# A change to a kernel

A Trainium2 kernel in raw Bass. Each change is traced through the code before it is run; then its result is given, and at the end why.

## The inputs

From the reference program:

~~~python
kernel_name = 'mk_adaln_d2_jaxref_r8_3ce3ea'
~~~

The reference program's inputs, by name, type and shape:

~~~text
L0_attn_x: float32 [16, 256, 128]
L0_attn_Wq: float32 [128, 128]
L0_attn_bq: float32 [128]
L0_attn_Wk: float32 [128, 128]
L0_attn_bk: float32 [128]
L0_attn_Wv: float32 [128, 128]
L0_attn_bv: float32 [128]
L0_attn_Wpos: float32 [128, 128]
L0_attn_Wout: float32 [128, 128]
L0_attn_bout: float32 [128]
L0_attn_u_bias: float32 [16, 8]
L0_attn_v_bias: float32 [16, 8]
L0_attn_ln_gamma: float32 [128]
L0_attn_ln_beta: float32 [128]
L0_ffn_router_w: float32 [8, 128]
L0_ffn_w_gate: float32 [8, 256, 128]
L0_ffn_w_up: float32 [8, 256, 128]
L0_ffn_w_down: float32 [8, 128, 256]
L0_c: float32 [16, 128]
L0_wmod: float32 [128, 768]
L1_attn_wq: float32 [128, 128]
L1_attn_bq: float32 [128]
L1_attn_wk: float32 [128, 128]
L1_attn_bk: float32 [128]
L1_attn_wv: float32 [128, 128]
L1_attn_bv: float32 [128]
L1_attn_wo: float32 [128, 128]
L1_attn_bo: float32 [128]
L1_ffn_w_gate: float32 [352, 128]
L1_ffn_w_up: float32 [352, 128]
L1_ffn_w_down: float32 [128, 352]
L1_c: float32 [16, 128]
L1_wmod: float32 [128, 768]
~~~

## The kernel

This version passes the check below. Parts that the changes do not touch are left out, as marked.

~~~python
import itertools
from contextlib import ExitStack
import numpy as np
import concourse.bass as bass
from concourse import mybir
F32 = mybir.dt.float32
F16 = mybir.dt.float16
I32 = mybir.dt.int32
ALU = mybir.AluOpType
ACT = mybir.ActivationFunctionType
AX_X = mybir.AxisListType.X
B, T, D = 16, 256, 128
H, DH = 16, 8
N = B * T
NT = N // 128
PAIRS = NT // 2
IL = 128 // B
HID, E = 256, 8
FF = 352
# ... lines 20 to 30 stand in the diff
    div = np.exp(np.arange(0, D, 2, dtype=np.float32) * np.float32(-np.log(10000.0) / D))
    ang = (pos * div).astype(np.float32)
    near = np.stack([np.sin(ang), np.cos(ang)], -1).reshape(T, D)
    far = np.stack([np.sin(-ang), np.cos(-ang)], -1).reshape(T, D)
    c[:, C_POS:C_POS + NPOS] = np.concatenate([near[::-1], far[1:]], 0).T
# ... lines 36 to 41 stand in the diff
        self.eng, self.sem, self.n, self.base = eng, sem, 0, 0
    def __call__(self, ins):
        self.n += 1
        ins.then_inc(self.sem, 1)
        self.eng.wait_ge(self.sem, self.base + self.n)
class Later:
    def __init__(self, eng, sem):
        self.eng, self.sem, self.n = eng, sem, 0
# ... lines 50 to 52 left out
    def wait(self):
        self.eng.wait_ge(self.sem, self.n)
def adaln_program(nc, a, out):
    consts = nc.inline_tensor(shape_constants(), name="shape_constants").ap()
    khi_d = nc.dram_tensor("keys_high", [128, N], F16, kind="Internal").ap()
    k4_d = nc.dram_tensor("keys_strips", [H, 4, 3, DH, 1024], F16, kind="Internal").ap()
    qv_d = nc.dram_tensor("queries_position", [H, 2, DH, N], F16, kind="Internal").ap()
    qu_d = nc.dram_tensor("queries_content", [H, 2, DH, N], F16, kind="Internal").ap()
    qvb_d = nc.dram_tensor("queries_position_batched", [128, N], F16, kind="Internal").ap()
    pos_d = nc.dram_tensor("positions_split", [H, 3, DH, 512], F16, kind="Internal").ap()
    den_d = nc.dram_tensor("sums", [2, N], F32, kind="Internal").ap()
    rec_d = nc.dram_tensor("inverse_sums", [2, N], F32, kind="Internal").ap()
    outer = ExitStack()
    def sb(name, shape, dt, ctx):
        return ctx.enter_context(nc.sbuf_tensor(name, shape, dt))
    def sem(name):
        return outer.enter_context(nc.semaphore(name))
    with outer:
        R1 = sb("R1", [128, N], F32, outer)
        R2 = sb("R2", [128, NT, D], F32, outer)
        CON = sb("CON", [128, C_TOT], F32, outer)
        MOD = [sb(f"MOD{l}", [128, 6, D], F32, outer) for l in range(2)]
        LNS = sb("LNS", [128, D], F32, outer)
        VEC3 = sb("VEC3", [128, 3], F32, outer)
# ... lines 77 to 79 left out
        XX = sb("XX", [128, 4 * N], F16, outer)
        YY = sb("YY", [128, 4 * N], F16, outer)
        RN = sb("RN", [E, 128], F32, outer)
        RT2 = sb("RT2", [128, 2, E], F16, outer)
        banks = [PS[:, i, :] for i in range(8)]
        XP, XC = ([XX[:, (2 * i + j) * N:(2 * i + j + 1) * N] for j in range(2)] for i in range(2))
        YP, YC = ([YY[:, (2 * i + j) * N // 2:(2 * i + j + 1) * N // 2] for j in range(2)] for i in range(2))
        WGN, WUN, WDN = (YY[:, N * i:N * i + N].bitcast(F32).rearrange("p (k d) -> p k d", k=16) for i in range(3))
# ... lines 88 to 93 stand in the diff
        BY_BATCH = R1[:, :].rearrange("p (b i) -> p b i", b=B)
        NUM = R1[:, :].rearrange("p (b q s a) -> p q s a b", q=8, s=4, a=8)
        at = ExitStack()
        REG = sb("REG", [128, 12288], F32, at)
        COL = sb("COL", [128, 8], F32, at)
        CTR = sb("CTR", [128, 2, 128], F32, at)
        BVR = sb("BVR", [128, 128], F32, at)
        BOUT = sb("BOUT", [128, 128], F32, at)
        WQT, WKT, WPT, WVT, WOT = (sb(n, [128, 128], F32, at) for n in ("WQT", "WKT", "WPT", "WVT", "WOT"))
        NQB = sb("NQB", [128, N], F16, at)
        PT = sb("PT", [128, 2, 512], F16, at)
        KC = [sb(f"KC{j}", [128, 4, T], F16, at) for j in range(2)]
        TB = [sb(f"TB{j}", [128, 320], F16, at) for j in range(2)]
        TM = [sb(f"TM{j}", [128, 288], F16, at) for j in range(2)]
# ... lines 108 to 113 stand in the diff
        EV = [REG[:, 8192 + 1024 * j:8192 + 1024 * j + 1024] for j in range(2)]
        RB = [REG[:, 10240 + 1024 * j:10240 + 1024 * j + 1024] for j in range(2)]
        NAT = [REG[:, 2048 * j:2048 * j + 2048].bitcast(F16) for j in range(6)]
        OB = [REG[:, 11264 + 512 * j:11264 + 512 * j + 512] for j in range(2)]
        TMP = [REG[:, 10240 + 512 * j:10240 + 512 * j + 512] for j in range(2)]
        VB = V[:, 0:B * 2 * H * VW].rearrange("p (b j h e) -> p b j h e", b=B, j=2, e=VW)
# ... lines 120 to 122 left out
        at.close()
        mo = ExitStack()
        HN1 = sb("HN1", [128, NT, D], F32, mo)
        XH = sb("XH", [128, 2, N], F16, mo)
# ... lines 127 to 173 left out
        ld_con, ld_pos, ld_w, ld_col = (sem(s) for s in ("ld_con", "ld_pos", "ld_w", "ld_col"))
# ... lines 175 to 178 left out
        khi_first, k_first, khi_out, k_out, qvb_out, qv_out, qu_out, pos_out, ones_set, w_low, hb_done, hi_done, x_high, f_round, l_tr, l_ev, root_done, centred, scale_done, mod_ready, bias_done, o_mul, l_mul = (sem(s) for s in ("khi_first", "k_first", "khi_out", "k_out", "qvb_out", "qv_out", "qu_out", "pos_out", "ones_set", "w_low", "hb_done", "hi_done", "x_high", "f_round", "l_tr", "l_ev", "root_done", "centred", "scale_done", "mod_ready", "bias_done", "o_mul", "l_mul"))
# ... lines 180 to 187 left out
        proj, high_done, stage, v_mm, v_done = (sem(s) for s in ("proj", "high_done", "stage", "v_mm", "v_done"))
        zeroed = sem("zeroed")
        x_in = [sem(f"x_in{p}") for p in range(2)]
        y_in = [sem(f"y_in{p}") for p in range(2)]
        max_mm, max_done, neg_ready = (sem(s) for s in ("max_mm", "max_done", "neg_ready"))
# ... lines 193 to 203 left out
            "l_q", "l_ex", "l_qd", "l_kv", "l_kvd", "l_kk", "l_kkd"))
        l_nd, l_ndd, l_o, l_od = (sem(s) for s in ("l_nd", "l_ndd", "l_o", "l_od"))
        f_w, f_tr, f_ev, f_gu, f_sg, f_h, f_ht, f_hv, f_y, f_out = (sem(s) for s in (
# ... lines 207 to 213 stand in the diff
        out_tok = out.rearrange("b (n l) d -> l b n d", l=IL)
        def projection(c):
            kind, chunk = (1, c) if c < 4 else (0, c - 4) if c < 12 else (1, c - 8) if c < 16 else (2, c - 16)
            return kind, chunk, banks[c % 6]
        def natural(c, part):
            kind, chunk, bank = projection(c)
            to = NAT[2 * kind + part][:, 512 * chunk:512 * chunk + 512]
            if kind == 1:
                return to.rearrange("p (i b) -> p i b", b=B), bank.rearrange("p (b i) -> p i b", b=B)
            return to, bank
        NORMS = ((1, 0), (1, 1), (1, 2), (2, 0), (1, 3), (2, 1), (2, 2), (2, 3))
        def turn(norm, q):
            return NORMS.index((norm, q)) + 1 if norm < 3 else 8 + 4 * (norm - 3) + q + 1
        FEATURES = [("q", c) for c in range(6)] + [("k", u) for u in range(8)] + [("q", 6), ("q", 7)] + [("k", u) for u in range(8, 16)]
        def feature(kind, n):
# ... lines 229 to 244 stand in the diff
        def _(sp):
            sp.dma_start(CON[:, C_BD:], consts[:, C_BD:]).then_inc(ld_con, 16)
            for l in range(2):
                sp.dma_start(CTR[0:16, l, :], a[f"L{l}_c"]).then_inc(ld_c, 16)
            def quarter(q):
                for l in range(IL):
                    sp.dma_start(R2[B * l:B * (l + 1), 8 * q:8 * q + 8, :], x_tok[l][:, 8 * q:8 * q + 8]).then_inc(ld_x[q], 16)
# ... lines 252 to 256 left out
            for i, w in enumerate(("Wq", "Wk", "Wv", "Wpos", "Wout")):
                sp.dma_start(WN[:, i, :], a["L0_attn_" + w]).then_inc(ld_w, 16)
            quarter(3)
            for i, v in enumerate(("bq", "bk", "u_bias", "v_bias", "ln_gamma", "ln_beta")):
                src = a["L0_attn_" + v]
                src = src.rearrange("(p o) -> p o", o=1) if len(src.shape) == 1 else \
                    src.rearrange("h (d o) -> (h d) o", o=1)
                sp.dma_start(COL[:, i:i + 1], src).then_inc(ld_col, 16)
            sp.dma_start(CON[:, :C_BD], consts[:, :C_BD]).then_inc(ld_pos, 16)
            for dst, v in ((BVR, "bv"), (BOUT, "bout")):
                sp.dma_start(dst[:, :], a["L0_attn_" + v].partition_broadcast(128)).then_inc(ld_col, 16)
            def positions(h):
                p = h % 2
                src = pos_d[h]
                window = bass.AP(src.tensor, src.offset, [[64, 4], [512, 3 * DH], [1, 319]])
                sp.dma_start(TB[p][0:96, 0:319], window).then_inc(x_in[p], 16)
            def maximum_positions(h):
                p = h % 2
                src = pos_d[h, 0]
                window = bass.AP(src.tensor, src.offset, [[32, 8], [512, DH], [1, 287]])
                for half in range(2):
                    sp.dma_start(TM[p][64 * half:64 * half + 64, 0:287], window).then_inc(y_in[p], 16)
            def key_operands(h):
                sp.dma_start(KC[h % 2][0:96, :, :].rearrange("p c j -> p (c j)"),
                             k4_d[h].rearrange("w k d x -> (w k d) x")).then_inc(x_in[h % 2], 16)
            def maximum_keys(h):
                sp.dma_start(KM[h % 2][:, :], khi_d[DH * h:DH * h + DH, :].rearrange("d (n j) -> n d j", n=B))\
                    .then_inc(y_in[h % 2], 16)
            def first_position_queries(h):
                p, rows = h % 2, slice(DH * h, DH * h + DH)
                for j in range(4):
                    cols = slice(1024 * (3 - j), 1024 * (3 - j) + 1024)
# ... lines 289 to 301 stand in the diff
                for j in range(4):
                    cols = slice(1024 * (3 - j), 1024 * (3 - j) + 1024)
                    sp.dma_start(XP[p][24 * j:24 * j + 16, cols], both[:, cols]).then_inc(x_in[p], 16)
                    sp.dma_start(XP[p][24 * j + 16:24 * j + 24, cols], high[:, cols]).then_inc(x_in[p], 16)
                both, high = qu_d[h].rearrange("k d x -> (k d) x"), qu_d[h, 0]
                for w in range(4):
                    cols = slice(1024 * w, 1024 * w + 1024)
                    sp.dma_start(XC[p][24 * w:24 * w + 16, cols], both[:, cols]).then_inc(x_in[p], 16)
                    sp.dma_start(XC[p][24 * w + 16:24 * w + 24, cols], high[:, cols]).then_inc(x_in[p], 16)
            sp.wait_ge(prep_done, 4)
# ... lines 312 to 341 stand in the diff
            for h in range(1, H):
                if h == 1:
# ... lines 344 to 354 stand in the diff
                    score_queries(h + 1)
            sp.wait_ge(max_mm, 8 * H)
            sp.dma_start(WGN[:, :, :], a["L0_ffn_w_gate"].rearrange("e (c p) d -> p (e c) d", p=128)).then_inc(ld_moe, 16)
# ... lines 358 to 361 left out
            for i, w in enumerate(("wq", "wk", "wv", "wo")):
# ... lines 363 to 368 left out
            sp.wait_ge(ev_done, H)
            sp.wait_ge(den_in, 16 * (H - 2))
            sp.dma_start(den_d[p].rearrange("(g x) -> g x", g=4), EV[p][DH:128:32, :]).then_inc(t_den_out, 16)
            sp.wait_ge(t_den_out, 16)
            sp.wait_ge(rec_out, 16 * (H - 2))
            sp.dma_start(RC[p][:, :], den_d[p].rearrange("(p x) -> p x", p=128)).then_inc(t_den_in, 16)
            sp.wait_ge(rec_ready, H)
            sp.wait_ge(rec_in, 64 * (H - 2))
            sp.dma_start(rec_d[p].rearrange("(p x) -> p x", p=128), RC[p][:, :]).then_inc(t_rec_out, 16)
            sp.wait_ge(t_rec_out, 16)
            sp.wait_ge(norm_done, H - 2)
            for g in range(4):
                sp.dma_start(RB[p][32 * g:32 * g + 32, :],
                             rec_d[p, 1024 * g:1024 * g + 1024].partition_broadcast(32)).then_inc(t_rec_in, 16)
            sp.wait_ge(t_norm, 1)
# ... lines 384 to 390 stand in the diff
                sp.dma_start(FN[:, at0:at0 + 256].rearrange("p (c d) -> p c d", c=2),
                             src[0:256, :].rearrange("(c p) d -> p c d", p=128)).then_inc(ld_ff, 16)
                sp.dma_start(FN[0:96, at0 + 256:at0 + 384], src[256:FF, :]).then_inc(ld_ff, 16)
            sp.dma_start(FN[:, 768:768 + FF], a["L1_ffn_w_down"]).then_inc(ld_ff, 16)
            for c in range(NT // 4 - 1):
                sp.wait_ge(f_out, 2 * c + 2)
                for l in range(IL):
                    sp.dma_start(out_tok[l][:, 4 * c:4 * c + 4, :],
                                 R2[B * l:B * (l + 1), 4 * c:4 * c + 4, :]).then_inc(stored, 16)
            sp.wait_ge(f_out, PAIRS)
            for l in range(IL):
                sp.dma_start(out_tok[l][:, NT - 4:NT - 1, :], R2[B * l:B * (l + 1), NT - 4:NT - 1, :]).then_inc(stored, 16)
            sp.wait_ge(f_out, U)
            for l in range(IL // 2):
                sp.dma_start(out_tok[l][:, NT - 1:, :], R2[B * l:B * (l + 1), NT - 1:, :]).then_inc(stored, 16)
            sp.wait_ge(stored, 16 * IL * (NT // 4) + 16 * IL // 2)
        @block.gpsimd
# ... lines 408 to 419 stand in the diff
                gp.tensor_tensor(LN[:, 2, tiles], LN[:, 1, tiles], LN[:, 5, tiles], ALU.pow).then_inc(root_done, 1)
                gp.wait_ge(root_done, turn(n, q))
                gp.tensor_tensor(LN[:, 3, tiles], LN[:, 0, tiles], LN[:, 2, tiles], ALU.mult).then_inc(rstd_ready, 1)
            def residual_bias(bias, gate, x, done):
                gp.tensor_tensor(bias, bias, gate, ALU.mult).then_inc(bias_done, 1)
                gp.wait_ge(bias_done, done)
                for c in range(8):
                    t = x[:, 4 * c:4 * c + 4, :]
                    last = gp.tensor_tensor(t, t, bias.unsqueeze(1).to_broadcast([128, 4, D]), ALU.add)
                last.then_inc(bias_done, 1)
                gp.wait_ge(bias_done, done + 1)
            def residual(products, x, tmp, done):
                for c in range(8):
                    gp.wait_ge(products, c + 1)
                    gp.tensor_tensor(R2[:, 4 * c:4 * c + 4, :], tmp[c % 2].rearrange("p (n d) -> p n d", n=4),
                                     x[:, 4 * c:4 * c + 4, :], ALU.add).then_inc(done, 1)
            for n, q in NORMS:
                quarter_root(n, q)
# ... lines 438 to 472 stand in the diff
                gp.dma_start(rec_d[p].rearrange("(p x) -> p x", p=128), RC[p][:, :]).then_inc(rec_out, 16)
                gp.wait_ge(rec_out, 16 * (h + 1))
# ... lines 475 to 478 left out
                gp.tensor_tensor(EV[p], EV[p], RB[p], ALU.mult).then_inc(norm_done, 1)
                gp.wait_ge(norm_done, h + 1)
# ... lines 481 to 487 stand in the diff
            gp.wait_ge(max_mm, 8 * H)
            gp.memset(FN, 0.0).then_inc(zeroed, 1)
# ... lines 490 to 510 left out
            def gap_exponential(half):
                gap = M1[2][:, 16 * half:16 * half + 16, 0]
                gp.wait_ge(gap_ready, half + 1)
                gp.tensor_tensor(gap, LN[:, 6, 16 * half:16 * half + 16], gap, ALU.pow).then_inc(cmb, 1)
# ... lines 515 to 547 left out
            def scale_input(q):
                k = slice(BLOCKS * q, BLOCKS * (q + 1))
                gp.wait_ge(x_round, q + 1)
                gp.tensor_tensor(XQ[:, :, :].rearrange("p n (k s) -> p (n k) s", s=16)[:, k],
                                 QS[0][:, :].rearrange("p (k s) -> p k s", s=16)[:, k],
                                 AM[2][:, k].unsqueeze(2).to_broadcast([128, BLOCKS, 16]), ALU.mult).then_inc(h_ready, 2)
            def scale_hidden(m):
# ... lines 555 to 558 left out
                gp.tensor_tensor(q, pair_buffers[v][0][:, 0:blocks],
                                 pair_buffers[v][4][:, 0:blocks].unsqueeze(2).to_broadcast([128, blocks, 16]), ALU.mult).then_inc(f_q, 1)
            def output(m):
# ... lines 562 to 564 left out
                gp.tensor_tensor(y, y, MOD[1][:, 5, :].unsqueeze(1).to_broadcast([128, n, D]), ALU.mult).then_inc(f_yg, 1)
# ... lines 566 to 585 left out
        def _(act):
            A = nc.scalar.activation
            act.wait_ge(pe_prep, 1)
            for l in range(2):
                A(CTR[:, l, 0:16], banks[l][:, 0:16], ACT.Silu).then_inc(act_s, 1)
            def centre_quarter(n, q, src, done):
                act.wait_ge(rstd_ready, turn(n, q))
                for t in range(8 * q, 8 * q + 8):
                    last = A(HN[:, t, :], src[:, t, :], ACT.Identity, bias=LN[:, 3, t:t + 1], scale=LN[:, 2, t:t + 1])
                    if t % 4 == 3:
                        last.then_inc(done, 1)
            def transposed_quarter(q):
                for c in (2 * q, 2 * q + 1):
                    act.wait_ge(t_done, c + 1)
                    A(BY_BATCH[:, :, 32 * c:32 * c + 32], banks[4 + c % 2].rearrange("p (i b) -> p b i", b=B), ACT.Identity,
                      bias=COL[:, 5:6], scale=COL[:, 4:5]).then_inc(t_evac, 1)
            def projected(c):
# ... lines 603 to 610 stand in the diff
                centre_quarter(1, q, R2, centred)
            centre_quarter(2, 0, HN, h_ready)
            act.wait_ge(ld_x[3], 128)
# ... lines 614 to 628 left out
            def shift_row(n, half):
                act.wait_ge(neg_ready, 2 * n + half + 1)
                row = XC[n % 2][96:97, :].rearrange("p (r m c t a) -> p r c t m a", r=2, m=64, c=2, t=2)
# ... lines 632 to 646 stand in the diff
                for u in range(8):
                    jt, up = u // 4, u % 4
                    act.wait_ge(st_mm, 8 * h + u + 1)
                    if up == 0 and h:
                        act.wait_ge(pv_mm, 2 * h + jt - 1)
                    elif u == 0:
                        act.wait_ge(khi_out, 16)
                        act.wait_ge(k_out, 16 * 12)
# ... lines 655 to 670 stand in the diff
                t = banks[4 + c % 2][:, :].rearrange("p (w i) -> p w i", w=4)
                A(W2[w][:, 0, k4, :], t, ACT.Copy, scale=WS).then_inc(m_ev, 1)
            act.wait_ge(m_tr, 13)
            A(RT2[:, 0, :], banks[4][:, 0:E], ACT.Copy, scale=WS).then_inc(m_ev, 1)
            act.wait_ge(num_out, 64 * (H - 1))
            act.wait_ge(t_num_out, 64)
            for c in range(8):
                if c >= 2:
                    act.wait_ge(o_mm, c - 1)
                A(OB[c % 2].rearrange("p (q a b) -> p q a b", q=4, a=8), NUM[:, c % 2::2, c // 2], ACT.Copy).then_inc(o_in, 1)
# ... lines 681 to 686 left out
            def expert_input(c):
                act.wait_ge(t_done, 8 + c + 1)
                A(XH[:, 0, 512 * c:512 * c + 512], banks[6 + c % 2], ACT.Copy).then_inc(t_evac, 1)
# ... lines 690 to 693 left out
            def feed_weights(part):
                act.wait_ge(f_tr, part + 1)
                if part == 0:
                    A(WGU, PS[:, 6:8, 0:FF], ACT.Copy).then_inc(f_ev, 1)
                else:
                    A(WD1[:, 0:2, :], banks[6][:, 0:256].rearrange("p (c d) -> p c d", c=2), ACT.Copy)
                    A(WD1[0:96, 2, :], banks[6][0:96, 256:384], ACT.Copy).then_inc(f_ev, 1)
            def high_hidden(tc, k):
                act.wait_ge(hb_done, 16 * tc + k + 3)
                act.wait_ge(y_mm, 8 * tc + k // 2 + 1)
                A(HH[k % 4][:, 0, :], HB[k % 2][:, :], ACT.Copy).then_inc(hi_done, 1)
# ... lines 705 to 726 left out
            for tc in range(8):
                for k in range(16):
                    act.wait_ge(gu_mm, 16 * tc + k + 1)
                    act.wait_ge(hb_done, 16 * tc + k + 1)
                    A(SG[k % 2][:, :], banks[k % 2][:, :], ACT.Silu, scale=1.0 / WS).then_inc(sg_done, 1)
# ... lines 732 to 736 left out
            def query_parts(c):
# ... lines 738 to 742 left out
                A(RL[n % 2][:, :], banks[c % 2], ACT.Relu, bias=BQ1).then_inc(l_ex, 1)
            def key_parts(u):
# ... lines 745 to 748 left out
                A(RL[n % 2][:, 0:256].rearrange("p (t d) -> p t d", t=2), k, ACT.Relu).then_inc(l_ex, 1)
# ... lines 750 to 768 left out
            def stationary(m):
# ... lines 770 to 773 left out
                A(XT[v][:, 0:n, :], banks[7][:, 0:128 * n].rearrange("p (u t) -> p u t", u=n), ACT.Copy).then_inc(f_xt, 1)
            def silu_gate(m):
                act.wait_ge(f_gu, m + 1)
                n = UNITS[m][1]
                A(SGP[:, 0:n, :], gate_up[:, 0:n, 0], ACT.Silu).then_inc(f_sg, 1)
            def evacuate_hidden(m):
# ... lines 780 to 786 left out
                A(HT[v][0:96, 0:n, 2, :], t[0:96, 0:n, 2], ACT.Copy).then_inc(f_hv, 1)
            def evacuate_output(m):
# ... lines 789 to 793 left out
                A(YB[v][:, 0:n, :], banks[6][:, 0:128 * n].rearrange("p (u d) -> p u d", u=n), ACT.Copy).then_inc(f_ye, 1)
# ... lines 795 to 812 left out
            for l in range(IL // 2, IL):
                act.dma_start(out_tok[l][:, NT - 1:, :], R2[B * l:B * (l + 1), NT - 1:, :]).then_inc(stored_last, 16)
            act.wait_ge(stored_last, 16 * IL // 2)
        @block.tensor
        def _(pe):
            mm, tr = nc.tensor.matmul, nc.tensor.transpose
            pe.wait_ge(ld_con, 16)
# ... lines 820 to 839 left out
            def project(c):
                kind, chunk, bank = projection(c)
                if c >= 6:
                    pe.wait_ge(stage, c - 5)
# ... lines 844 to 857 left out
            mm(banks[7][:, 0:NPOS], WPT[:, :], CON[:, C_POS:C_POS + NPOS], start=True, stop=True).then_inc(pe_prep, 1)
# ... lines 859 to 869 left out
                last.then_inc(v_mm, 1)
            pe.wait_ge(stage, 24)
            pe.wait_ge(v_done, 8)
# ... lines 873 to 881 stand in the diff
                    pe.wait_ge(max_done, g - 1)
                yp = YP[p][:, :].rearrange("p (m a) -> p a m", a=32)
                yc = YC[p][:, :].rearrange("p (m a) -> p a m", a=32)
                for i in range(2):
                    tiles = [(slice(64 * r, 64 * r + 64), 16 * c + 2 * g + i, banks[bank + r][64 * c:64 * c + 64, T * i:T * i + T])
                             for r in range(2) for c in range(2)]
                    for rows, a, o in tiles:
                        mm(o, yp[rows, a], TM[p][rows, 31 - a:31 - a + T], start=True, stop=False)
                    for rows, a, o in tiles:
                        last = mm(o, yc[rows, a], KM[p][rows, :], start=False, stop=True)
                last.then_inc(max_mm, 1)
            def scores(h, k):
                p, g = h % 2, 8 * h + k // 2
                jt, bank = k // 8, BANKS[k % 8]
                if k == 0:
                    pe.wait_ge(x_in[p], X_FIRST[p] + X_LOADS * (h // 2))
# ... lines 898 to 916 left out
            def context_part(h, jt, half):
                if half == 0:
# ... lines 919 to 921 left out
                    elif jt == 0:
                        pe.wait_ge(max_done, 8)
                p = P[jt].rearrange("p (q b x) -> p b q x", q=8, b=B)
                for b in range(8 * half, 8 * half + 8):
                    c, g = b // 4, b % 4
                    v0 = ((b * 2 + jt) * H + h) * VW
                    last = mm(PV[32 * g:32 * g + 32, c, :].rearrange("p (q x) -> p q x", q=8), V[:, v0:v0 + 32], p[:, b],
                              start=(jt == 0 and c % 2 == 0), stop=(jt == 1), skip_group_check=True)
                if half:
                    last.then_inc(pv_mm, 1)
            for g in range(8):
                maximum_scores(0, g)
# ... lines 934 to 945 stand in the diff
            context_part(H - 1, 1, 1)
            pe.wait_ge(ld_moe, 64)
            pe.wait_ge(max_done, 8 * H)
            for c in range(12):
                if c >= 2:
                    pe.wait_ge(w_low, c - 1)
                src = (WGN, WUN, WDN)[c // 4]
                for j in range(4):
                    last = tr(banks[4 + c % 2][:, 128 * j:128 * j + 128], src[:, 4 * (c % 4) + j, :], ident)
# ... lines 955 to 983 left out
            def feed_transposes(part):
                pe.wait_ge(f_w, part + 1)
# ... lines 986 to 998 left out
            def logits(half):
                pe.wait_ge(x_high, 4 * half + 4)
# ... lines 1001 to 1058 left out
            def queries(c):
# ... lines 1060 to 1182 left out
        def _(ve):
            TT, TS, STT = nc.vector.tensor_tensor, nc.vector.tensor_scalar, nc.vector.scalar_tensor_tensor
            step = Chain(ve, dve)
# ... lines 1186 to 1201 left out
            def quarter_statistics(q, done, count):
                tiles = slice(8 * q, 8 * q + 8)
                ve.wait_ge(done, count)
# ... lines 1205 to 1228 left out
            def quarter_modulated(order, q, dst, scale, shift, ready=h_ready):
# ... lines 1230 to 1234 left out
                for c in (2 * q, 2 * q + 1):
                    t = dst[:, 4 * c:4 * c + 4, :]
                    norm.wait()
                    TT(t, t, shift.unsqueeze(1).to_broadcast([128, 4, D]), ALU.add).then_inc(ready, 1)
                    yield
            def quantised(x, m, s, am, chain, done):
# ... lines 1241 to 1259 left out
                STT(m, s, 1.5 * 2 ** 22, m, ALU.max, ALU.subtract).then_inc(done, 1)
                yield
            def feed_weights():
                ve.wait_ge(ld_ff, 80)
                for part, (lo, nb) in enumerate(((0, 48), (768, FF // 16))):
                    w = FN[:, lo:lo + 16 * nb].rearrange("p (k s) -> p k s", s=16)
                    t = [b[:, 0:16 * nb].rearrange("p (k s) -> p k s", s=16) for b in (WS0, WS1)]
                    if part:
                        ve.wait_ge(f_w, part)
                    yield from quantised(w, t[0], t[1], [v[:, 0:nb] for v in WAM], norm, f_wround)
                    ve.wait_ge(f_wround, part + 1)
                    TT(w, t[0], WAM[2][:, 0:nb].unsqueeze(2).to_broadcast([128, nb, 16]), ALU.mult).then_inc(f_w, 1)
# ... lines 1272 to 1275 left out
            def modulated(q):
# ... lines 1277 to 1285 left out
                step(last)
            def modulation(l):
                ve.wait_ge(pe_prep, 2 + l)
                nc.vector.tensor_copy(MOD[l][:, 0:4, :], banks[2 * l].rearrange("p (m d) -> p m d", m=4))
                step(nc.vector.tensor_copy(MOD[l][:, 4:6, :], banks[2 * l + 1][:, 0:256].rearrange("p (m d) -> p m d", m=2)))
                for m in (1, 4):
                    last = TS(MOD[l][:, m, :], MOD[l][:, m, :], 1.0, None, ALU.add)
                step(last)
            def gates(l):
                for m in (2, 5):
                    gate, sign = MOD[l][:, m, :], LNS[:, :]
                    step(TS(sign, gate, 0.0, 2.0, ALU.is_ge, ALU.mult))
# ... lines 1298 to 1303 stand in the diff
                                             CTR[:, l, 0:16].unsqueeze(1).to_broadcast([128, 7, 16]))
            last.then_inc(prep_done, 1)
            input_statistics(0)
# ... lines 1307 to 1310 left out
            statistics(HN, slice(0, 8))
# ... lines 1312 to 1314 left out
            statistics(HN, slice(8, 16))
# ... lines 1316 to 1319 left out
            nc.vector.tensor_copy(VEC3[:, 0:1], COL[:, 1:2]).then_inc(prep_done, 1)
# ... lines 1321 to 1334 left out
            for c in range(24):
                kind, chunk, bank = projection(c)
                low, product = natural(c, 1)
                ve.wait_ge(high_done, c + 1)
                STT(low, product, VEC3[:, kind:kind + 1], natural(c, 0)[0],
                    ALU.add, ALU.subtract).then_inc(stage, 1)
# ... lines 1341 to 1349 left out
            def maximum(h, g):
                bank = maximum_banks(h, g)
                ve.wait_ge(max_mm, 8 * h + g + 1)
                nc.vector.tensor_reduce(MX[h % 2][:, :].rearrange("p (r a) -> p r a", r=2)[:, :, 2 * g:2 * g + 2],
                                        PS[:, bank:bank + 2, :].rearrange("p r (i j) -> p r i j", i=2), AX_X, ALU.max)\
                    .then_inc(max_done, 1)
            def negate(h, half):
                ve.wait_ge(max_done, 8 * h + 4 * half + 4)
                if h:
                    ve.wait_ge(neg_in[half], 64 * h)
                TS(NEG[half][:, :].rearrange("p (r a) -> p r a", r=2),
                   MX[h % 2][:, :].rearrange("p (r a) -> p r a", r=2)[:, :, 8 * half:8 * half + 8],
                   -1.0, None, ALU.mult).then_inc(neg_ready, 1)
            def evacuate_context(h):
                ve.wait_ge(pv_mm, 2 * h + 2)
                if h >= 2:
# ... lines 1366 to 1394 stand in the diff
                    w, k4 = c // 4, slice(4 * (c % 4), 4 * (c % 4) + 4)
                    t = banks[4 + c % 2][:, :].rearrange("p (w i) -> p w i", w=4)
                    STT(W2[w][:, 1, k4, :], t, WS, W2[w][:, 0, k4, :], ALU.mult, ALU.subtract).then_inc(w_low, 1)
            p_end = (H - 1) % 2
            evacuate_context(H - 1)
# ... lines 1400 to 1404 left out
            TT(EV[p_end], EV[p_end], RB[p_end], ALU.mult).then_inc(t_norm, 1)
# ... lines 1406 to 1408 left out
            def gate_projection(c, bank, gate, tmp, product, added):
                if c >= 2:
                    ve.wait_ge(added, c - 1)
                TT(tmp.rearrange("p (n d) -> p n d", n=4), bank.rearrange("p (n d) -> p n d", n=4),
                   gate.unsqueeze(1).to_broadcast([128, 4, D]), ALU.mult).then_inc(product, 1)
# ... lines 1414 to 1416 left out
            def expert_low(c):
                cols = slice(512 * c, 512 * c + 512)
                ve.wait_ge(t_evac, 8 + c + 1)
                TT(XH[:, 1, cols], banks[6 + c % 2], XH[:, 0, cols], ALU.subtract).then_inc(x_high, 1)
            gate = Later(ve, gate_dve)
            def gating(half):
# ... lines 1423 to 1429 left out
                ve.wait_ge(lg_mm, half + 1)
# ... lines 1431 to 1458 left out
                TT(gap, gap, top, ALU.subtract).then_inc(gap_ready, 1)
                yield
                ve.wait_ge(cmb, half + 1)
# ... lines 1462 to 1550 left out
            def low_hidden(tc, k):
                ve.wait_ge(hi_done, 16 * tc + k + 1)
                TT(HH[k % 4][:, 1, :], HB[k % 2][:, :], HH[k % 4][:, 0, :], ALU.subtract).then_inc(h_even, 1)
# ... lines 1554 to 1572 left out
            def feature_map(dst, e, r, done):
                STT(dst, e, 1.0, r, ALU.min, ALU.add).then_inc(done, 1)
# ... lines 1575 to 1591 left out
            def masked_products(b):
                ve.wait_ge(l_kkm, b + 1)
                TT(KVM[:, b, 0:D], banks[4 + b % 2][:, 0:128], blockdiag, ALU.mult).then_inc(l_kkd, 1)
                TS(KVM[:, b, D:], blockdiag[:, 0:D:DH], banks[4 + b % 2][:, 128:129], None, ALU.mult).then_inc(l_kkd, 1)
# ... lines 1596 to 1618 left out
            def quotients(c):
# ... lines 1620 to 1628 left out
                TT(CT[c % 2][:, :].rearrange("p (b j h e) -> p b j h e", b=2, j=2, e=DH),
                   nd[:, :, :, 0:D].rearrange("p b j (h e) -> p b j h e", e=DH),
                   z.unsqueeze(4).to_broadcast([128, 2, 2, H, DH]), ALU.mult).then_inc(l_ndd, 1)
# ... lines 1632 to 1646 left out
            def hidden(m):
# ... lines 1648 to 1653 left out
                TT(HQ[v][:, 0:n, :], SGP[:, 0:n, :], gate_up[:, 0:n, 1], ALU.mult).then_inc(f_h, 1)
# ... lines 1655 to 1697 left out
~~~

## The check

Each version is built for the chip and then run in the instruction-level simulator with its race detector on. The run must end, and the outputs must be finite and agree with the reference within bounds. A version can fail by a data race, a semaphore race, a deadlock, NaN or inf, wrong values, a read of memory that it has not written, or a refusal by the build. The simulator fills memory that was never written with NaN and refuses most reads of bytes that still belong to an earlier tile.

## Change 1, to the kernel above

~~~diff
--- before.py
+++ after.py
@@ -20,11 +20,12 @@
 NPOS = 2 * T - 1
 ND = D + H
 SCALE = float(DH) ** -0.5
-C_POS, C_BD, C_ID, C_TOT = 0, 512, 640, 768
+C_POS, C_BD, C_ID, C_OWN, C_TOT = 0, 512, 640, 768, 784
 WS = 64.0
 VW = DH + 1
 BANKS = (0, 4, 2, 6, 1, 5, 3, 7)
 NAT_K, NAT_QV, NAT_QU = 0, 2, 4
+FIRST = 3
 def shape_constants():
     c = np.zeros((128, C_TOT), np.float32)
     pos = np.arange(T, dtype=np.float32)[:, None]
@@ -36,6 +37,9 @@
     r = np.arange(128)
     c[:, C_BD:C_BD + 128] = (r[:, None] // DH == r[None, :] // DH)
     c[:, C_ID:C_ID + 128] = np.eye(128)
+    own = r[:, None] % 64 // 8
+    c[:, C_OWN:C_OWN + 8] = own == np.arange(8)
+    c[:, C_OWN + 8:C_OWN + 16] = 7 - own == np.arange(8)
     return c
 class Chain:
     def __init__(self, eng, sem):
@@ -88,6 +92,7 @@
         W2 = [XX[:, N * i:N * i + N].rearrange("p (s k d) -> p s k d", s=2, k=16) for i in (0, 2, 1)]
         ST = [PS[:, 0:2, :], PS[:, 2:4, :]]
         PV = PS[:, 6:8, :].rearrange("p k (c x) -> p (k c) x", c=2)
+        YPD, YCD = ([YY[:, 2 * N + T * (2 * i + j):2 * N + T * (2 * i + j + 1)] for j in range(2)] for i in range(2))
         ident = CON[:, C_ID:C_ID + 128]
         blockdiag = CON[:, C_BD:C_BD + 128]
         R1_bi = R1[:, :].rearrange("p (i b) -> p b i", b=B)
@@ -108,6 +113,7 @@
         KM = [sb(f"KM{j}", [128, T], F16, at) for j in range(2)]
         V = sb("V", [128, B * 2 * H * VW + 32], F32, at)
         MX = [sb(f"MX{j}", [128, 32], F32, at) for j in range(2)]
+        OWN = sb("OWN", [128, 16], F16, at)
         NEG = [sb(f"NEG{j}", [128, 16], F16, at) for j in range(2)]
         RC = [sb(f"RC{j}", [128, 32], F32, at) for j in range(2)]
         P = [REG[:, 4096 * j:4096 * j + 4096] for j in range(2)]
@@ -207,7 +213,9 @@
             "f_w", "f_tr", "f_ev", "f_gu", "f_sg", "f_h", "f_ht", "f_hv", "f_y", "f_out"))
         f_ye, f_yg, x_round, f_xtr, f_wround = (sem(s) for s in ("f_ye", "f_yg", "x_round", "f_xtr", "f_wround"))
         stored = sem("stored")
-        y_second = [sem(f"y_second{p}") for p in range(2)]
+        y_dense = [sem(f"y_dense{p}") for p in range(2)]
+        y_wide = [sem(f"y_wide{p}") for p in range(2)]
+        qvb_first, qu_first = sem("qvb_first"), sem("qu_first")
         l_feat, stored_last = sem("l_feat"), sem("stored_last")
         block = outer.enter_context(nc.Block())
         x_tok = a["L0_attn_x"].rearrange("b (n l) d -> l b n d", l=IL)
@@ -229,16 +237,16 @@
             return FEATURES.index((kind, n))
         PARTS = (0, 1, 0)
         X_FIRST, X_LOADS = (16 * (12 + 12 + 2), 16 * (8 + 8 + 2)), 16 * (8 + 8 + 2)
-        Y_FIRST, Y_LOADS, Y_SECOND = (16 * (16 + 16 + 3), 16 * (8 + 16 + 3)), 16 * (8 + 16 + 3), 16 * 8
+        Y_LOADS, Y_DENSE = 16 * 3, 16 * 2
         def batch_pair(chunk):
             b = 8 * (chunk % 2) + chunk // 2
             return slice(b, b + 5, 4)
-        def maximum_queries(eng, h, src, half, done):
-            for s in range(8):
-                rows = 64 * half + 8 * (7 - s)
-                eng.dma_start(YP[h % 2][rows:rows + 8, :].rearrange("p (n s a) -> p s n a", n=8, s=8)[:, s],
-                              src[:, N // 2 * half:N // 2 * half + N // 2].rearrange("p (n s a) -> p s n a", n=8, s=8)[:, s])\
-                    .then_inc(done[h % 2], 16)
+        def bursts(h):
+            if h == 0:
+                slots = [(k, 1, g) for g, k in enumerate((0, 1, 3, 4, 6, 7, 9, 10))]
+            else:
+                slots = [(2 * g - 4, h + 1, g) for g in range(2, 8)]
+            return [slot for slot in slots + [(12, h + 2, 0), (14, h + 2, 1)] if slot[1] < H]
         def maximum_banks(h, g):
             return 6 if h == 0 and g % 2 else 4
         @block.sync
@@ -289,13 +297,6 @@
                     for k, part in enumerate(PARTS):
                         to = 24 * j + 8 * k
                         sp.dma_start(XP[p][to:to + 8, cols], NAT[NAT_QV + part][rows, cols]).then_inc(x_in[p], 16)
-            def first_content_queries(h):
-                p, rows = h % 2, slice(DH * h, DH * h + DH)
-                for w in range(4):
-                    for k, part in enumerate(PARTS):
-                        to = 24 * w + 8 * k
-                        sp.dma_start(XC[p][to:to + 8, 1024 * w:1024 * w + 1024],
-                                     NAT[NAT_QU + part][rows, 1024 * w:1024 * w + 1024]).then_inc(x_in[p], 16)
             def score_queries(h):
                 p = h % 2
                 both, high = qv_d[h].rearrange("k d x -> (k d) x"), qv_d[h, 0]
@@ -312,30 +313,39 @@
             for k, part in enumerate((0, 0, 1)):
                 sp.dma_start(pos_d[:, k, :, 0:NPOS], PT[:, part, 0:NPOS]).then_inc(pos_out, 16)
             sp.wait_ge(pos_out, 48)
-            sp.wait_ge(zeroed, 14)
+            def maximum_stationaries(h):
+                sp.dma_start(YPD[h % 2], qvb_d[DH * h:DH * h + DH, :].rearrange("d (k x) -> k d x", x=T)).then_inc(y_dense[h % 2], 16)
+                sp.dma_start(YCD[h % 2], qu_d[h, 0].rearrange("d (n t) -> n d t", n=B)).then_inc(y_dense[h % 2], 16)
+            first = slice(0, FIRST * DH)
+            sp.wait_ge(zeroed, 8)
             for h in range(2):
                 positions(h)
                 maximum_positions(h)
             sp.wait_ge(high_done, 12)
-            sp.dma_start(khi_d[0:2 * DH, :], NAT[NAT_K][0:2 * DH, :]).then_inc(khi_first, 16)
+            sp.dma_start(khi_d[first, :], NAT[NAT_K][first, :]).then_inc(khi_first, 16)
+            sp.wait_ge(high_done, 16)
+            sp.dma_start(qvb_d[first, :], NQB[first, :]).then_inc(qvb_first, 16)
+            sp.wait_ge(khi_first, 16)
+            maximum_keys(0)
             sp.wait_ge(stage, 12)
             for h in range(2):
                 for k, part in enumerate((0, 0, 1)):
                     sp.dma_start(k4_d[h, :, k].rearrange("w d x -> d w x"),
                                  NAT[NAT_K + part][DH * h:DH * h + DH, :].rearrange("p (w x) -> p w x", w=4)).then_inc(k_first, 16)
-            sp.wait_ge(khi_first, 16)
-            for h in range(2):
-                maximum_keys(h)
-            sp.wait_ge(high_done, 16)
-            maximum_queries(sp, 0, NQB[0:DH, :], 0, y_in)
+            sp.wait_ge(qvb_first, 16)
+            sp.wait_ge(qu_first, 16)
+            maximum_stationaries(0)
             sp.wait_ge(stage, 16)
             first_position_queries(0)
             sp.wait_ge(k_first, 16 * 6)
             key_operands(0)
-            sp.wait_ge(stage, 24)
-            first_content_queries(0)
+            maximum_keys(1)
+            maximum_stationaries(1)
             key_operands(1)
-            maximum_queries(sp, 1, NQB[DH:2 * DH, :], 0, y_in)
+            sp.wait_ge(max_mm, 8)
+            maximum_positions(2)
+            maximum_keys(2)
+            maximum_stationaries(2)
             sp.wait_ge(qv_out, 32)
             sp.wait_ge(qu_out, 32)
             score_queries(1)
@@ -344,11 +354,12 @@
                     sp.wait_ge(khi_out, 16)
                     sp.wait_ge(k_out, 16 * 12)
                     sp.wait_ge(qvb_out, 16)
+                if h + 2 < H:
+                    sp.wait_ge(max_mm, 8 * h + 8)
+                    maximum_positions(h + 2)
+                    maximum_keys(h + 2)
+                    maximum_stationaries(h + 2)
                 if h + 1 < H:
-                    sp.wait_ge(max_mm, 8 * h)
-                    maximum_positions(h + 1)
-                    maximum_keys(h + 1)
-                    maximum_queries(sp, h + 1, qvb_d[DH * h + DH:DH * h + 2 * DH, :], 0, y_in)
                     sp.wait_ge(st_mm, 8 * h)
                     positions(h + 1)
                     key_operands(h + 1)
@@ -384,7 +395,7 @@
             for g in range(4):
                 sp.dma_start(R1[DH * h:DH * h + DH, :].rearrange("p (c g x) -> p c g x", c=4, g=4)[:, :, g],
                              EV[p][32 * g:32 * g + DH, :].rearrange("p (c x) -> p c x", c=4)).then_inc(t_num_out, 16)
-            sp.wait_ge(zeroed, 15)
+            sp.wait_ge(zeroed, 9)
             for k, w in enumerate(("gate", "up")):
                 src = a["L1_ffn_w_" + w]
                 at0 = 384 * k
@@ -408,12 +419,10 @@
         def _(gp):
             gp.memset(LN[:, 5, :], -0.5).then_inc(zeroed, 1)
             gp.memset(LN[:, 6, :], float(np.exp(1.0))).then_inc(zeroed, 1)
-            for t in (*YP, *YC, *TM):
-                gp.memset(t[:, :].bitcast(F32), 0.0).then_inc(zeroed, 1)
-            gp.wait_ge(zeroed, 8)
+            gp.wait_ge(zeroed, 2)
             for t in KC:
                 gp.memset(t[96:97, :, :], 1.0).then_inc(zeroed, 1)
-            gp.wait_ge(zeroed, 10)
+            gp.wait_ge(zeroed, 4)
             def quarter_root(n, q):
                 tiles = slice(8 * q, 8 * q + 8)
                 gp.wait_ge(var_ready, turn(n, q))
@@ -438,35 +447,28 @@
             for t in (*XP, *XC):
                 gp.memset(t[:, :].bitcast(F32), 0.0).then_inc(zeroed, 1)
             gp.memset(V[:, :], 1.0).then_inc(ones_set, 1)
-            rest = slice(2 * DH, 128)
+            rest = slice(FIRST * DH, 128)
             gp.wait_ge(high_done, 12)
             gp.dma_start(khi_d[rest, :], NAT[NAT_K][rest, :]).then_inc(khi_out, 16)
             gp.wait_ge(stage, 12)
             for k, part in enumerate((0, 0, 1)):
                 for w in range(4):
-                    gp.dma_start(k4_d[2:H, w, k], NAT[NAT_K + part][rest, 1024 * w:1024 * w + 1024]).then_inc(k_out, 16)
+                    gp.dma_start(k4_d[2:H, w, k], NAT[NAT_K + part][2 * DH:128, 1024 * w:1024 * w + 1024]).then_inc(k_out, 16)
             gp.wait_ge(stage, 24)
             for part in range(2):
                 gp.dma_start(qv_d[1:H, part], NAT[NAT_QV + part][DH:128, :]).then_inc(qv_out, 16)
-            for part in range(2):
-                gp.dma_start(qu_d[1:H, part], NAT[NAT_QU + part][DH:128, :]).then_inc(qu_out, 16)
+            for part, h in ((0, FIRST), (1, 1)):
+                gp.dma_start(qu_d[h:H, part], NAT[NAT_QU + part][DH * h:128, :]).then_inc(qu_out, 16)
             gp.dma_start(qvb_d[rest, :], NQB[rest, :]).then_inc(qvb_out, 16)
-            maximum_queries(gp, 1, NQB[DH:2 * DH, :], 1, y_second)
             gp.wait_ge(mod_ready, 1)
             gp.wait_ge(h_ready, 8)
             gp.wait_ge(ld_col, 128)
             residual_bias(BOUT[:, :], MOD[0][:, 2, :], R2, 1)
-            def later_queries(h):
-                if h < H:
-                    gp.wait_ge(max_mm, 8 * (h - 1))
-                    gp.wait_ge(qvb_out, 16)
-                    maximum_queries(gp, h, qvb_d[DH * h:DH * h + DH, :], 1, y_second)
             def sums_to_dram(h):
                 gp.wait_ge(ev_done, h + 1)
                 gp.dma_start(den_d[h % 2].rearrange("(g x) -> g x", g=4), EV[h % 2][DH:128:32, :]).then_inc(den_out, 16)
                 gp.wait_ge(den_out, 16 * (h + 1))
                 gp.dma_start(RC[h % 2][:, :], den_d[h % 2].rearrange("(p x) -> p x", p=128)).then_inc(den_in, 16)
-                later_queries(h + 3)
             def normalise(h):
                 p = h % 2
                 gp.wait_ge(rec_ready, h + 1)
@@ -481,7 +483,6 @@
                 for g in range(4):
                     gp.dma_start(R1[DH * h:DH * h + DH, :].rearrange("p (c g x) -> p c g x", c=4, g=4)[:, :, g],
                                  EV[p][32 * g:32 * g + DH, :].rearrange("p (c x) -> p c x", c=4)).then_inc(num_out, 16)
-            later_queries(2)
             for h in range(H - 1):
                 sums_to_dram(h)
                 normalise(h)
@@ -603,8 +604,9 @@
                 kind, chunk, bank = projection(c)
                 act.wait_ge(proj, c + 1)
                 if kind == 1:
-                    A(NQB[:, :].rearrange("p (r q i) -> p q r i", r=4, q=4)[:, :, :, 32 * chunk:32 * chunk + 32],
-                      bank.rearrange("p (q r i) -> p q r i", q=4, r=4), ACT.Identity, bias=VEC3[:, 1:2])
+                    for r in range(2):
+                        A(NQB[:, 2048 * r + 256 * (7 - chunk):2048 * r + 256 * (8 - chunk)].rearrange("p (w c i) -> p w c i", w=2, c=4),
+                          bank.rearrange("p (c w i) -> p w c i", c=4, w=4)[:, 2 * r:2 * r + 2], ACT.Identity, bias=VEC3[:, 1:2])
                 A(*natural(c, 0), ACT.Identity, bias=VEC3[:, kind:kind + 1]).then_inc(high_done, 1)
             for q in range(3):
                 act.wait_ge(ld_x[q], 128)
@@ -632,15 +634,18 @@
                 for r in range(2):
                     for c in range(2):
                         act.dma_start(row[:, r, c, half], NEG[half][64 * c:64 * c + 64, 8 * r:8 * r + 8]).then_inc(neg_in[half], 16)
-            def content_rows(h, src, batches):
-                for n in batches:
-                    act.dma_start(YC[h % 2][8 * n:8 * n + 8, T * (n % 8):T * (n % 8) + T],
-                                  src[:, T * n:T * n + T]).then_inc(y_in[h % 2], 16)
-            act.wait_ge(zeroed, 14)
+            def first_content_queries(h):
+                p, rows = h % 2, slice(DH * h, DH * h + DH)
+                for w in range(4):
+                    for k, part in enumerate(PARTS):
+                        to = 24 * w + 8 * k
+                        act.dma_start(XC[p][to:to + 8, 1024 * w:1024 * w + 1024],
+                                      NAT[NAT_QU + part][rows, 1024 * w:1024 * w + 1024]).then_inc(x_in[p], 16)
             act.wait_ge(high_done, 24)
-            content_rows(0, NAT[NAT_QU][0:DH, :], range(B))
-            maximum_queries(act, 0, NQB[0:DH, :], 1, y_in)
-            content_rows(1, NAT[NAT_QU][DH:2 * DH, :], range(B))
+            act.dma_start(qu_d[0:FIRST, 0], NAT[NAT_QU][0:FIRST * DH, :]).then_inc(qu_first, 16)
+            act.wait_ge(zeroed, 8)
+            act.wait_ge(stage, 24)
+            first_content_queries(0)
             shift_row(0, 0)
             shift_row(0, 1)
             for h in range(H):
@@ -655,16 +660,8 @@
                     elif u == 4:
                         act.wait_ge(qv_out, 32)
                     A(P[jt][:, 1024 * up:1024 * up + 1024].rearrange("p (k x) -> p k x", k=2), ST[u % 2], ACT.Exp).then_inc(exp_done, 1)
-                    if u in (4, 7) and h + 1 < H:
-                        shift_row(h + 1, (u - 4) // 3)
-                    if h + 2 < H:
-                        if u == 0:
-                            act.wait_ge(max_mm, 8 * h + 8)
-                        if h and u < 4:
-                            content_rows(h + 2, qu_d[h + 2, 0], range(4 * u, 4 * u + 4))
-                        elif not h and u >= 6:
-                            act.wait_ge(qu_out, 32)
-                            content_rows(h + 2, qu_d[h + 2, 0], range(8 * u - 48, 8 * u - 40))
+                    if u in (3, 6) and h + 1 < H:
+                        shift_row(h + 1, (u - 3) // 3)
             for c in range(12):
                 act.wait_ge(m_tr, c + 1)
                 w, k4 = c // 4, slice(4 * (c % 4), 4 * (c % 4) + 4)
@@ -873,9 +870,8 @@
             def maximum_scores(h, g):
                 p, n, bank = h % 2, 8 * h + g, maximum_banks(h, g)
                 if g == 0:
-                    pe.wait_ge(y_in[p], Y_FIRST[p] + Y_LOADS * (h // 2))
-                    if h:
-                        pe.wait_ge(y_second[p], Y_SECOND * ((h + 1) // 2))
+                    pe.wait_ge(y_in[p], Y_LOADS * (h // 2 + 1))
+                    pe.wait_ge(y_wide[p], 8 * (h // 2 + 1))
                 if h:
                     pe.wait_ge(max_done, n)
                 elif g >= 2:
@@ -934,12 +930,13 @@
             for h in range(H):
                 for k in range(16):
                     scores(h, k)
-                    if h + 1 < H and k % 2 == 0:
-                        maximum_scores(h + 1, k // 2)
+                    for follows, head, g in bursts(h):
+                        if follows == k:
+                            maximum_scores(head, g)
                     if h and k == 3:
                         context_part(h - 1, 1, 0)
                         context_part(h - 1, 1, 1)
-                    if k == 12:
+                    if k == 11:
                         context_part(h, 0, 0)
                         context_part(h, 0, 1)
             context_part(H - 1, 1, 0)
@@ -1298,6 +1295,8 @@
                     step(STT(gate, gate, -1.0, gate, ALU.mult, ALU.max))
                     step(TS(gate, gate, 0.25, None, ALU.max))
                     step(STT(gate, sign, -1.0, gate, ALU.add, ALU.mult))
+            ve.wait_ge(ld_con, 16)
+            step(nc.vector.tensor_copy(OWN[:, :], CON[:, C_OWN:C_OWN + 16]))
             ve.wait_ge(act_s, 2)
             for l in range(2):
                 last = nc.vector.tensor_copy(CTR[:, l, 16:128].rearrange("p (r b) -> p r b", b=16),
@@ -1366,29 +1365,47 @@
                     ve.wait_ge(num_out, 64 * (h - 1))
                 elif h == 0:
                     ve.wait_ge(qu_out, 32)
-                    ve.wait_ge(y_in[1], Y_FIRST[1])
-                    ve.wait_ge(y_second[1], Y_SECOND)
                 nc.vector.tensor_copy(EV[h % 2].rearrange("p (c x) -> p c x", c=4), PV).then_inc(ev_done, 1)
             def inverse_sums(h):
                 ve.wait_ge(den_in, 16 * (h + 1))
                 nc.vector.reciprocal(RC[h % 2][:, :], RC[h % 2][:, :]).then_inc(rec_ready, 1)
+            def widened(h, piece):
+                p = h % 2
+                if piece == 0:
+                    ve.wait_ge(y_dense[p], Y_DENSE * (h // 2 + 1))
+                    if h >= 2:
+                        ve.wait_ge(max_mm, 8 * (h - 1))
+                j = 2 * (piece % 4)
+                if piece < 4:
+                    to = YP[p][:, :].rearrange("p (n s a) -> p s n a", n=8, s=8)[:, j:j + 2]
+                    queries = YPD[p].rearrange("p (n a) -> p n a", n=8).unsqueeze(1).to_broadcast([128, 2, 8, 32])
+                    own = OWN[:, 8 + j:10 + j].unsqueeze(2).unsqueeze(3).to_broadcast([128, 2, 8, 32])
+                else:
+                    to = YC[p][:, :].rearrange("p (n t) -> p n t", n=8)[:, j:j + 2]
+                    queries = YCD[p].unsqueeze(1).to_broadcast([128, 2, T])
+                    own = OWN[:, j:j + 2].unsqueeze(2).to_broadcast([128, 2, T])
+                TT(to, queries, own, ALU.mult).then_inc(y_wide[p], 1)
+            def burst(h, g):
+                maximum(h, g)
+                if g % 4 == 3:
+                    negate(h, g // 4)
+            for piece in range(8):
+                widened(0, piece)
             for g in range(8):
-                maximum(0, g)
-                if g % 4 == 3:
-                    negate(0, g // 4)
+                burst(0, g)
+                widened(1, g)
             for h in range(H):
-                if h + 1 < H:
-                    for g in range(8):
-                        maximum(h + 1, g)
-                        if g % 4 == 3:
-                            negate(h + 1, g // 4)
-                        if g == 2 and h:
-                            evacuate_context(h - 1)
-                        if g == 6 and h:
-                            inverse_sums(h - 1)
-                else:
-                    evacuate_context(h - 1)
-                    inverse_sums(h - 1)
+                for k in range(16):
+                    for follows, head, g in bursts(h):
+                        if follows == k:
+                            burst(head, g)
+                            if head == h + 1 < H - 1 and g >= 2:
+                                for piece in ((0,), (1,), (2,), (3,), (4, 5), (6, 7))[g - 2]:
+                                    widened(head + 1, piece)
+                    if h and k == 3:
+                        evacuate_context(h - 1)
+                    if h and k == 11:
+                        inverse_sums(h - 1)
             def weights_low(chunks):
                 for c in chunks:
                     ve.wait_ge(m_ev, c + 1)
~~~

### Trace

1. The hunks in order:
- Constants: `C_OWN`, `C_TOT` 784, `FIRST = 3`, and two 8-column masks in `shape_constants`.
- Views `YPD`, `YCD` on YY columns 2N to 2N+1024. New tile `OWN` [128,16] fp16.
- Semaphores `y_dense`, `y_wide`, `qvb_first`, `qu_first` replace `y_second`. `Y_LOADS` becomes 48, `Y_DENSE` 32. `bursts` schedules the maxima.
- SP: `maximum_stationaries`, reordered first loads, and loads for head h+2 after `max_mm` 8h+8.
- GpSimd: the YP, YC, TM memsets and `later_queries` go. `zeroed` thresholds drop. `rest` starts at row 24.
- ACT: new NQB layout, `first_content_queries` moved here, `content_rows` removed, `shift_row` at u 3 and 6.
- PE: new waits, `bursts`, context at k == 11.
- DVE: `OWN` copy, `widened`, `burst`, a new loop.

2. Counts of `zeroed`. Two LN memsets give 2, KC gives 4, XP and XC give 8, and FN gives 9. The printed waits are 2, 4, 8 and 9. All agree.

3. Are the cleared bytes still needed? YP is written by pieces 0 to 3, s = 0..7 in pairs, each 8x32 columns: 2048 columns on 128 rows. YC is the same with eight blocks of 256. TM rows 0:128 get columns 0:287, and the PE reads at most 31+256 = 287. Nothing unwritten is read.

4. Does the mask select the right rows? For row r, own = (r%64)//8. `YPD` row 8k+d holds qvb columns 256k onward. NQB puts chunk s at 2048r + 256(7-s), so group w = 7-s holds s, and mask column 8+s is 1 where 7-own == s. That matches the old rows `64 * half + 8 * (7 - s)`. Within a group, n = 4w+c with batch 4c+2r+w. The old layout had position 4r'+q for batch 4q+r', with r' = 2r+w, which is the same order. `YCD` row 8n+d holds `qu_d` columns 256n onward, placed in block n%8 as before. `TM` rows 8w+d still carry offset 32w. The values match, and masked products are finite times 0.

5. Operands of `widened`. The output steps are 32, 256, 1; queries 0, 32, 1; mask 1, 0, 0: three free dimensions. Both SBUF inputs start at partition 0, so the Trainium skill's VectorE warning on inputs in different quadrants does not apply. `OWN` is copied from `CON` columns 768:784 after `ld_con` 16. The first DMA loads `CON[:, C_BD:]`, which includes them. The later `CON[:, :C_BD]` load is disjoint.

6. Space. Growth is 64 bytes for CON and 32 for OWN. The printed tiles come to about 199,400 bytes, with lines 77 to 79 omitted; the usable size is about 212,992. The growth is small.

7. `y_in`. Per head there are two `maximum_positions` DMAs and one `maximum_keys`, so 48. PE waits 48, 96, and so on. Head 2's loads follow `max_mm` 8, after PE passed its wait for 48. Head 3's follow `max_mm` 16. TM and KM reuse is ordered by the same wait.

8. `y_dense` and `y_wide`. Two DMAs give 32 per head. Head h+2's are issued after `max_mm` 8h+8. PE reached that only after `y_wide` of head h, which DVE raised after reading YPD. `widened(h, 0)` waits for `max_mm` 8(h-1), all of head h-2's reads of YP and YC. Head 2 waits 8; head 15 waits 112. Each `y_wide` wait of 8, 16, up to 64 can be met only by its own pieces.

9. DRAM sources. Heads 0 to 2 read `khi_d`, `qvb_d` and `qu_d[.,0]` rows below 24, written under `khi_first`, `qvb_first` and `qu_first`, all waited on by SP. Is NQB complete at `high_done` 16? Kind 1 uses c 0..3 and 12..15, so yes. Head 3 onward follows `khi_out` and `qvb_out` at h == 1 and `qu_out` 32 before the loop. `qu_d[1:H, 1]` still comes from GpSimd, and `k4_d[2:H]` keeps its rows. Covered.

10. Could the schedule deadlock? At h = 0, PE issues head 1 g 0..7 after k 0,1,3,4,6,7,9,10, then head 2 g 0,1 after 12,14. DVE iterates the same list. `widened(2)` runs after g 2..7 as pieces 0,1,2,3,(4,5),(6,7), finished before head 2 g 0. Its DMA needs `max_mm` 8 only. `widened(1, g)` inside `burst(0, g)` needs `maximum_stationaries(1)`, which stands before SP's `max_mm` wait and needs stage and high counts already produced. No cycle.

11. Middle trip, h = 7. Head 8 g 2,3 at k 0,2; context of head 6 and its evacuation at k 3; g 4..7 at k 4..10; `context_part(7, 0)` at 11; head 9 g 0,1 at 12,14. SP sends head 9's stationaries after `max_mm` 64, reached in trip 6. ACT at u 3 needs `neg_ready` 17, from g 3 at k 2, before the scores of u 3. At u 6 it needs g 7 at k 10, before k 13. `context_part(7, 0)` at k 11 needs the P[0] exponentials, u 0..3, whose scores end at k 7. It also follows evacuation of head 6.

12. Last trips. At h = 13, head 15 is widened and g 0,1 issued. At h = 14, `head == h + 1 < H - 1` is false, so no head 16. At h = 15, `bursts` is empty, and DVE evacuates 14 at k 3 and inverts at k 11. `max_mm` ends at 128.

13. REG reuse. EV lies on NAT 4. `qu_first` is waited on by SP before the stationaries, hence before DVE. The content DMAs raise `x_in[0]`, count 12+12+2, waited on by PE before `pv_mm`. `qu_out` is waited on directly. P[0] over NAT 0 and 1 is ordered by `khi_out`, `k_out`, and SP's waits on `khi_first` and `k_first` before `key_operands(0)`. The dropped waits are replaced.

14. Banks and WDN. Head 0 alone uses banks 6 and 7, and the first context waits for `max_done` 8. Bursts otherwise keep bank 4 and the `max_done` n wait. WDN covers YPD, but its load waits for `max_mm` 128. Lines 898 to 916 (the waits on `neg_in`) are left out. ACT's earlier `shift_row` still follows the scores of k 7 and k 13. Any alias of upper YY in the omitted lines is not settled. The load there begins after `high_done` 24, when the natural projections are complete.

15. Forecast. No fault follows from the printed lines. The riskiest new access is DVE overwriting YP and YC for head h+2 while PE may still read head h. The line `ve.wait_ge(max_mm, 8 * (h - 1))` closes it. Residual doubt lies in the omitted aliases and waits. The version should pass.

Verdict before the run: it passes the check (chance of passing: 85 in 100).

### Result

The version passed the check. It also gave the right result on a Trainium2 chip.

## Why change 1 passed

A near version failed with a data race:

~~~text
RaceCondition: Serialization hazard (Pool instruction with Q7 core 6 writing SBUF partitions 96-111 then Pool instruction with Q7 core 0 writing SBUF partitions 96-111): the earlier instruction is Pool instruction #6 and engine Pool is only synchronized with Pool instructions through #4 when the current instruction issues; two Q7 cores both reading, or both writing, the same 16 SBUF partitions at the same time can corrupt data and hang the Pool engine (seen on trn2 hardware). Make the Pool engine wait for the earlier instruction's completion before it issues the current one.
Earlier instruction:
[cut]
~~~

From that version to this one:

~~~diff
--- before.py
+++ after.py
@@ -420,4 +420,5 @@
             gp.memset(LN[:, 5, :], -0.5).then_inc(zeroed, 1)
             gp.memset(LN[:, 6, :], float(np.exp(1.0))).then_inc(zeroed, 1)
+            gp.wait_ge(zeroed, 2)
             for t in KC:
                 gp.memset(t[96:97, :, :], 1.0).then_inc(zeroed, 1)
~~~

The easiest place to break was the start of the GpSimd queue. The change deletes the YP, YC and TM memsets and their `gp.wait_ge(zeroed, 8)`. The LN memsets then stand directly before `gp.memset(t[96:97, :, :], 1.0)`.

The LN memsets cover all partitions from start 0, so core 6 writes 96-111. The KC memset starts at partition 96, and cores count from the operand's start, so its core 0 serves 96-111. The destinations are different tensors, but two cores work on the same 16 partitions.

`gp.wait_ge(zeroed, 2)` makes both LN memsets complete before the first KC memset issues. In the earlier kernel `gp.wait_ge(zeroed, 8)` did this, after the memsets now removed. `gp.wait_ge(zeroed, 4)` separates KC from later Pool work.

The near version differs only by lacking `gp.wait_ge(zeroed, 2)`. Its message names core 6 then core 0 writing 96-111. The pair is likely an LN memset and the first KC memset, since the instruction listing is cut.

The deciding rule comes from the message: Pool must wait for the earlier instruction when two cores would both write the same 16 partitions. The Trainium skill's GPSIMD page adds that consecutive Pool instructions are no barrier between cores.

The trace in hindsight. The forecast was right. Step 2 touches the deciding place, but only counts `zeroed` ("All agree"). It never asks what the wait at 2 orders, so the Pool core hazard was not examined. Step 15 names the DVE overwrite of YP and YC as riskiest; `ve.wait_ge(max_mm, 8 * (h - 1))` does close that. Step 10 places `widened(1, g)` inside `burst(0, g)`, while the code calls it right after that burst in the same loop. The space sum of step 6 recounts to 199,404 bytes over the printed tiles. Steps 6 and 14 left space, `neg_in` waits and YY aliases to omitted lines. The pass shows that the build found space and that the check saw no fault there. The chip run gave the right result.

To carry over. When a change removes GpSimd memsets together with their wait, check each pair of Pool instructions that no wait now separates, adjacent or not, with different start partitions for two Q7 cores on the same 16 partitions, even where the tensors differ.
